# A change to a kernel

A Trainium2 kernel in raw Bass. Each change is traced through the code before it is run; then its result is given, and at the end why.

## The inputs

From the reference program:

~~~python
kernel_name = 'mk_seq_preln_d1_jaxref_r8_09df77'
_drawn_inputs = setup_inputs
def setup_inputs(seed: int=0):
    np.random.seed(seed)
    _w = jnp.asarray
    def _L0_attn_setup():
        import jax, jax.numpy as jnp
        import numpy as np
        HIDDEN = 512
        HEADS = 32
        D_K = HIDDEN // HEADS
        key = jax.random.key(seed)
        ks = jax.random.split(key, 5)
        scale = 1.0 / np.sqrt(HIDDEN)
        x = jax.random.normal(ks[0], (2, 256, HIDDEN), dtype=jnp.float32)
        w_q = jax.random.uniform(ks[1], (HIDDEN, HIDDEN), jnp.float32, -scale, scale)
        w_k = jax.random.uniform(ks[2], (HIDDEN, HIDDEN), jnp.float32, -scale, scale)
        w_v = jax.random.uniform(ks[3], (HIDDEN, HIDDEN), jnp.float32, -scale, scale)
        w_o = jax.random.uniform(ks[4], (HIDDEN, HIDDEN), jnp.float32, -scale, scale)
        return {'x': x, 'w_q': w_q, 'w_k': w_k, 'w_v': w_v, 'w_o': w_o}
    _L0_attn_in = _L0_attn_setup()
    def _L0_ffn_setup():
        import jax, jax.numpy as jnp
        import numpy as np
        import math
        SQRT7 = math.sqrt(7.0)
        EPS = 1e-05
        def int4_quant(x):
            beta = jnp.mean(jnp.abs(x), axis=-1, keepdims=True)
            x_q = jnp.clip(jnp.round(x * SQRT7 / (beta + EPS)), -8, 7)
            return x_q * (beta * SQRT7) / SQRT7
        def int8_quant(x):
            gamma = jnp.max(jnp.abs(x), axis=-1, keepdims=True)
            x_q = jnp.clip(jnp.round(x * 127.0 / (gamma + EPS)), -128, 127)
            return x_q * gamma / 127.0
        def bitlinear(x, w, scale):
            w_mean = jnp.mean(jnp.abs(w))
            w_q = jnp.clip(jnp.round(w / (w_mean + EPS)), -1.0, 1.0)
            w_eff = w_q * w_mean * scale
            return jnp.einsum('...i,oi->...o', x, w_eff)
        key = jax.random.key(seed)
        ks = jax.random.split(key, 4)
        H, I = (512, 1376)
        B, S = (2, 256)
        x = jax.random.normal(ks[0], (B, S, H), dtype=jnp.float32)
        w_gate = jax.random.uniform(ks[1], (I, H), jnp.float32, -1.0, 1.0) / np.sqrt(H)
        w_up = jax.random.uniform(ks[2], (I, H), jnp.float32, -1.0, 1.0) / np.sqrt(H)
        w_down = jax.random.uniform(ks[3], (H, I), jnp.float32, -1.0, 1.0) / np.sqrt(I)
        ones = jnp.ones((1,), jnp.float32)
        return {'x': x, 'w_gate': w_gate, 'w_up': w_up, 'w_down': w_down, 's_gate': ones, 's_up': ones, 's_down': ones}
    _L0_ffn_in = _L0_ffn_setup()
    _d = {'L0_attn_x': _L0_attn_in['x'], 'L0_attn_w_q': _L0_attn_in['w_q'], 'L0_attn_w_k': _L0_attn_in['w_k'], 'L0_attn_w_v': _L0_attn_in['w_v'], 'L0_attn_w_o': _L0_attn_in['w_o'], 'L0_ffn_w_gate': _L0_ffn_in['w_gate'], 'L0_ffn_w_up': _L0_ffn_in['w_up'], 'L0_ffn_w_down': _L0_ffn_in['w_down'], 'L0_ffn_s_gate': _L0_ffn_in['s_gate'], 'L0_ffn_s_up': _L0_ffn_in['s_up'], 'L0_ffn_s_down': _L0_ffn_in['s_down']}
    _x0 = _d['L0_attn_x']
    _d['L0_attn_x'] = jax.random.normal(jax.random.fold_in(jax.random.key(seed), 1), (2, 1024, 512), dtype=_x0.dtype)
    del _x0
    return _d
def setup_inputs(seed=0):
    import zlib
    import numpy as np
    out = dict(_drawn_inputs(seed))
    spreads = {}
    factors = {}
    for name, (base, spread) in spreads.items():
        noise = np.random.default_rng([zlib.crc32(name.encode()), seed]).standard_normal(out[name].shape)
        drawn = base * np.exp(spread * noise) if base else spread * noise
        out[name] = jnp.asarray(drawn.astype(out[name].dtype))
    for name, factor in factors.items():
        out[name] = (out[name] * factor).astype(out[name].dtype)
    return out
~~~

## The kernel

This version passes the check below. Parts that the changes do not touch are left out, as marked.

~~~python
from contextlib import ExitStack
import numpy as np
import concourse.bass as bass
from concourse import mybir
ALU = mybir.AluOpType
ACT = mybir.ActivationFunctionType
AX = mybir.AxisListType
F32 = mybir.dt.float32
BF16 = mybir.dt.bfloat16
FP16 = mybir.dt.float16
I32 = mybir.dt.int32
I16 = mybir.dt.int16
P = 128
BATCH, SEQ, HID = 2, 1024, 512
HEADS, DK = 32, 16
INTER = 1376
# ... lines 17 to 24 left out
BT = SEQ // P
KT = HID // P
SH = P // DK
SUPERS = BATCH * HEADS // SH
SPB = HEADS // SH
GH = 4
HALF = 512
KEYT = SEQ // P
STEPS = 4 * KEYT
EARLY_TRANSPOSES = {4: 8, 5: 10, 6: 12, 7: 14}
AHEAD = 16
SIDE = 64
PAIRS = SH // 2
ROWS = 3 * DK
AUG = ROWS + 2
AUX_HIGH, AUX_LOW = 32768.0, 8.0
HALF_RANGE = 32768.0
# ... lines 42 to 48 stand in the diff
WEIGHT_ROUNDS = (17, 22, 27)
JOBS = 4 * SUPERS
UNITS = 4 * SUPERS
# ... lines 52 to 58 stand in the diff
NORM_BANK = (7, 6, 3)
CHUNKS = ((0, 512), (512, 512), (1024, INTER - 1024))
NCH = len(CHUNKS)
WCOL = KT * INTER
DCOL = IT * HID
XRING = 8
TAIL = 16
def build(nc, x, wqT, wkT, wvT, woT, wgT, wuT, wdT, s_gate, s_up, s_down, out):
    ctx = ExitStack()
    with ctx:
        def sb(name, shape, dt):
            return ctx.enter_context(nc.sbuf_tensor(name, shape, dt))
        def sem(name):
            return ctx.enter_context(nc.semaphore(name))
        parts_d = nc.dram_tensor("parts_d", [SUPERS, 2, SH, 2, DK, SEQ], FP16, kind="Internal").ap()
        att_d = nc.dram_tensor("att_d", [BATCH, 2 * DK, SH, SPB, SEQ], F32, kind="Internal").ap()
        rden_d = nc.dram_tensor("rden_d", [BATCH, SH, SPB, SEQ], F32, kind="Internal").ap()
        XV = sb("XV", [P, 4, 4096], F32)
        QK = sb("QK", [P, 2, PAIRS, 2, SEQ], FP16)
        PB = sb("PB", [P, 3, GH, HALF], F32)
        spl = sb("spl", [P, 2, 3, HALF], FP16)
        qk32 = sb("qk32", [P, 2, HALF], F32)
        Vg = sb("Vg", [P, 2, KEYT, GH, 32], F32)
        wqk = sb("wqk", [P, 2, 2, KT, HID], FP16)
        wo = sb("wo", [P, KT, HID], F32)
        OS = sb("OS", [P, 2, HALF], F32)
        tg = sb("tg", [P, KT, INTER], FP16)
        tu = sb("tu", [P, KT, INTER], FP16)
        td = sb("td", [P, IT, HID], FP16)
        ident = sb("ident", [P, P], F32)
        identb = sb("identb", [P, P], BF16)
        identh = sb("identh", [P, P], FP16)
        ones = sb("ones", [P, P], F32)
# ... lines 92 to 99 left out
        nmb = sb("nmb", [P, 4, 2, 2, 2], FP16)
        nmT = sb("nmT", [2 * GH, 2, HALF], FP16)
# ... lines 102 to 109 left out
        wtot = sb("wtot", [P, 3], F32)
        wmean = sb("wmean", [P, 3], F32)
# ... lines 112 to 126 left out
        def xin(t):
            if t < 4:
                return PB[:, 0, t]
            if t < BT:
                return XV[:, 3, (t - 4) * HID:(t - 3) * HID]
            return XV[:, 2, (t - BT) * HID:(t - BT + 1) * HID]
        xnr = PB[:, 1]
        tern = [tg[:, :, :].rearrange("p k n -> p (k n)"), tu[:, :, :].rearrange("p k n -> p (k n)"),
                td[:, :, :].rearrange("p k n -> p (k n)")]
        QUARTERS = (INTER, INTER, DCOL // 4)
# ... lines 137 to 150 left out
        hin = XV[:, 3, 0:2 * INTER].rearrange("p (s n) -> p s n", s=2)
        rel = XV[:, 3, 2 * INTER:2 * INTER + 1024].rearrange("p (s n) -> p s n", s=2)
        xr = wqk[:, :, :, :, :].rearrange("p a b k n -> p (a b k n)").bitcast(F32).rearrange("p (t n) -> p t n", t=XRING)
        outt = PB[:, 1, 0:2]
        vgb = Vg[:, :, :, :, :].rearrange("p s k h d -> p (s k h d)").bitcast(BF16)
        xh16 = xh.bitcast(BF16).rearrange("p s (n two) -> p s n two", two=2)[:, :, :, 0]
        hin16 = hin.bitcast(BF16).rearrange("p s (n two) -> p s n two", two=2)[:, :, :, 0]
        xqT = vgb[:, 1024:2048].bitcast(FP16).rearrange("p (s k t) -> p s k t", s=2, k=KT)
        qiT = PB[:, 2].rearrange("p h n -> p (h n)").bitcast(FP16)[:, 0:2 * IT * P].rearrange(
            "p (s k t) -> p s k t", s=2, k=IT)
        wraw = [t[:, :, :].rearrange("p k n -> p (k n)").bitcast(F32)[:, 0:KT * HID].rearrange("p (k n) -> p k n", k=KT)
                for t in (td, tu)] + [wo[:, :, :]]
        wv = PB[:, 2].rearrange("p h n -> p (h n)").bitcast(FP16).rearrange("p (a k n) -> p a k n", a=2, k=KT)
        wpart = [wqk[:, 0], wqk[:, 1], wv]
        xparts = [XV[:, b, :].bitcast(FP16).rearrange("p (a k t) -> p a k t", a=2, k=KT) for b in range(BATCH)]
        crow = OS[0:1, :, :].bitcast(FP16).rearrange("p r n -> p (r n)").rearrange("p (r n) -> p r n", r=2)
        ps = ctx.enter_context(nc.psum_tensor("ps", [P, 8, 512], F32))
# ... lines 168 to 174 left out
        w_abs, w_tot, w_psum, w_fac, w_step = sem("w_abs"), sem("w_tot"), sem("w_psum"), sem("w_fac"), sem("w_step")
        w_round, w_min, w_tern = ([sem(f"{name}{w}") for w in range(3)] for name in ("w_round", "w_min", "w_tern"))
        s_psum3 = sem("s_psum3")
        job_psum, job_copy, job_split, spl_step = sem("job_psum"), sem("job_copy"), sem("job_split"), sem("spl_step")
# ... lines 179 to 187 left out
        rows_psum, rows_used = sem("rows_psum"), sem("rows_used")
        nm_in = [sem(f"nm_in{r}") for r in range(2)]
        st_psum, probs, av_done = sem("st_psum"), sem("probs"), sem("av_done")
        os_copy, os_out = sem("os_copy"), [sem(f"os_out{r}") for r in range(2)]
# ... lines 192 to 210 left out
        def first(n, limit):
            return isinstance(n, int) and n < limit
        def step_items(step):
            found = []
            for j in range(4):
                n = (step + AHEAD) * 4 + j
                found.append((n // SUP_ITEMS, n % SUP_ITEMS // UNIT_ITEMS, n % UNIT_ITEMS))
            return found
        def item_at(sup, unit, k):
# ... lines 220 to 234 stand in the diff
        def tile_bank(t):
            return t % 4 if t < BT else 6 + t % 2
        def pe_tile_transpose(pe, t):
            pe.wait_ge(xn_ready, t + 1)
            back = 4 if t < BT else 2
            if t == BT:
                pe.wait_ge(job_copy, JOBS_AHEAD)
            elif t >= back:
                pe.wait_ge(xt_copy, t - back + 1)
                pe.wait_ge(xl_ready, t - back + 1)
            for k in range(KT):
                last = nc.tensor.transpose(ps[:, tile_bank(t), k * P:(k + 1) * P], xnr[:, t % 4, k * P:(k + 1) * P], ident[:])
            last.then_inc(xt_psum, 1)
        PRODUCTS = ((0, 0), (0, 1), (1, 0))
        def pe_tile_values(pe, t, k):
# ... lines 250 to 254 left out
                    pe.wait_ge(xt_copy, t + 4)
                    pe.wait_ge(xl_ready, t + 4)
                if t >= 2:
                    pe.wait_ge(v_copy, t - 1)
            for m, (a, b) in enumerate(PRODUCTS):
                last = nc.tensor.matmul(ps[:, 4 + t % 2, :], xparts[t // BT][:, a, k, t % BT * P:(t % BT + 1) * P],
                                        wv[:, b, k, :], start=(k == 0 and m == 0), stop=(k == KT - 1 and m == 2))
            if k == KT - 1:
# ... lines 263 to 270 stand in the diff
            nc.tensor.matmul(ps[:, NORM_BANK[w], w:w + 1], ones[:], sqsum[:, w:w + 1], start=True, stop=True)\
                .then_inc(wn_psum, 1)
        def pe_job(pe, n, m):
            sup, qk, half = job_of(n)
# ... lines 275 to 282 stand in the diff
                    pe.wait_ge(w_low, 2 - qk)
                    pe.wait_ge(xt_copy, 4 + 4 * half)
                    pe.wait_ge(xl_ready, 4 + 4 * half)
                    if n >= 2:
                        pe.wait_ge(job_copy, n - 1)
            group = sup % SPB
            last = nc.tensor.matmul(ps[:, job_bank(n), :], wqk[:, qk, a, k, group * P:(group + 1) * P],
                                    xparts[sup // SPB][:, b, k, half * HALF:(half + 1) * HALF],
                                    start=(m == 0), stop=(m == 3 * KT - 1))
            if m == 3 * KT - 1:
                last.then_inc(job_psum, 1)
        def pe_scores(pe, sup, unit, k):
            qt, p, side, kh = item_of(k)
            set_, half = unit // 2, unit % 2
            at = item_at(sup, unit, k)
            if k == 0:
                if unit == 0:
                    pe.wait_ge(k_stack, sup * 64 + 64)
                if unit < 2:
                    pe.wait_ge(q_stack[half], sup * 64 + 64)
            if at < S_BANKS:
                pe.wait_ge(xt_copy, BT)
                pe.wait_ge(xl_ready, BT)
            else:
                pe.wait_ge(s_used, at - S_BANKS + 1)
            rows = slice(side * SIDE, side * SIDE + ROWS)
            nc.tensor.matmul(ps[:, at % S_BANKS, :],
# ... lines 310 to 325 stand in the diff
            last.then_inc(rows_psum, 1)
# ... lines 327 to 343 stand in the diff
        def pe_av(pe, sup, step):
            unit, kt = step // KEYT, step % KEYT
            set_, at = unit // 2, sup * 4 + unit
            pe.wait_ge(probs, sup * 4 * STEPS + (4 * step + 4))
# ... lines 348 to 393 stand in the diff
            for g in groups:
                if g == 0:
                    pe.wait_ge(att_ready, t + 1)
                    if t == 0:
                        pe.wait_ge(wo_in, 64)
                        pe.wait_ge(s_used, SUP_ITEMS * SUPERS)
                    elif t < BT:
# ... lines 401 to 403 left out
                last = nc.tensor.matmul(ps[:, out_bank(t), :], att[:, t % 2, g, :], wo[:, g, :],
                                        start=(g == 0), stop=(g == SPB - 1))
                if g == SPB - 1:
                    last.then_inc(o_psum, 1)
        def pe_xq_transpose(pe, t):
# ... lines 409 to 411 left out
            dst = ps[:, 1, :].bitcast(BF16)
            for k in range(KT):
                last = nc.tensor.transpose(dst[:, k * P:(k + 1) * P], xh16[:, t % 2, k * P:(k + 1) * P], identb[:])
            last.then_inc(xq_psum, 1)
        def pe_gate_up(pe, t, c):
# ... lines 417 to 419 left out
            for w, bank, done, used in ((tg, 2, g_psum, rel_ready), (tu, 4, u_psum, h_ready)):
                if n >= 2:
                    pe.wait_ge(used, n - 1)
                for k in range(KT):
                    last = nc.tensor.matmul(ps[:, bank + n % 2, 0:width], xqT[:, t % 2, k, :],
                                            w[:, k, at:at + width], start=(k == 0), stop=(k == KT - 1))
                last.then_inc(done, 1)
        def pe_inner_transpose(pe, t):
# ... lines 428 to 430 left out
            for k in (8, 9, 10, 0, 1, 2, 3, 4, 5, 6, 7):
                n = P if k < IT - 1 else ILAST
                dst = ps[:, 6, :].bitcast(BF16)[0:n, k * P:(k + 1) * P] if k < 8 else \
                    ps[:, 1, :].bitcast(BF16)[0:n, (k - 4) * P:(k - 3) * P]
                last = nc.tensor.transpose(dst, hin16[:, t % 2, k * P:k * P + n], identb[:])
                if k in (10, 7):
                    last.then_inc(qt_psum, 1)
        def pe_down(pe, t):
# ... lines 439 to 441 left out
            for k in range(IT):
                n = P if k < IT - 1 else ILAST
                last = nc.tensor.matmul(ps[:, 7, :], qiT[0:n, t % 2, k, :], td[0:n, k, :],
                                        start=(k == 0), stop=(k == IT - 1))
            last.then_inc(d_psum, 1)
# ... lines 447 to 449 left out
        def _(pe):
# ... lines 451 to 460 left out
            for n in range(JOBS_AHEAD):
                for m in range(3 * KT):
                    pe_job(pe, n, m)
# ... lines 464 to 467 left out
                if n == 3:
                    pe.wait_ge(s_in, 48)
                    nc.tensor.matmul(ps[:, 4, 0:3], ones[0:1, :], srow[:], start=True, stop=True).then_inc(s_psum3, 1)
            pe.wait_ge(ident_ok, 3)
            item = 0
            def items(n):
                for k in range(item, item + n):
                    pe_scores(pe, 0, k // UNIT_ITEMS, k % UNIT_ITEMS)
                return item + n
            for t in range(TILES):
# ... lines 478 to 480 left out
                for k in range(KT):
                    pe_tile_values(pe, t, k)
                    if k % 2 == 1:
                        item = items(2)
                        if item == 44:
                            pe_max_rows(pe, 0)
            for sup in range(SUPERS):
                pe_superunit(pe, sup, sup == SUPERS - 1)
            pe.wait_ge(os_copy, UNITS)
            pe.wait_ge(s_used, SUP_ITEMS * SUPERS)
            pe.wait_ge(rows_used, UNITS)
# ... lines 492 to 494 left out
            pe.wait_ge(w_fac, 3)
# ... lines 496 to 510 left out
        def act_tile_copy(act, t):
            b = t // BT
            act.wait_ge(xt_psum, t + 1)
            nc.scalar.activation(xparts[b][:, 0, :, t % BT * P:(t % BT + 1) * P],
                                 ps[:, tile_bank(t), :].rearrange("p (k t) -> p k t", k=KT), ACT.Copy, scale=X_SCALE)\
                .then_inc(xt_copy, 1)
        def act_value_copy(act, t):
# ... lines 518 to 520 left out
            nc.scalar.activation(XV[:, 3 - t // BT, t % BT * HID:(t % BT + 1) * HID], ps[:, 4 + t % 2, :], ACT.Copy,
                                 scale=vback[:, 1:2])\
                .then_inc(v_copy, 1)
        def act_job(act, n):
            act.wait_ge(job_psum, n + 1)
            if n >= 2:
                act.wait_ge(job_split, n - 1)
            nc.scalar.activation(qk32[:, n % 2, :], ps[:, job_bank(n), :], ACT.Copy,
                                 scale=1.0 / (X_SCALE * W_SCALE)).then_inc(job_copy, 1)
# ... lines 530 to 533 left out
        def act_weights(act, w, c, n):
            act.wait_ge(wn_scale, CHAIN.index(w) + 1)
            act.wait_ge(wn_sum, CHAIN.index(w) + 1)
            nc.scalar.activation(wpart[w][:, 0, :, c:c + n], wraw[w][:, :, c:c + n], ACT.Copy, scale=wscale[:, w:w + 1])\
# ... lines 538 to 541 left out
                act.wait_ge(w_low, 5)
            if w == 2 and q == 3:
                act.wait_ge(down_zero, 1)
            nc.scalar.activation(ternq(w, q), raw(w, q), ACT.Abs, accum_out=wsum[:, w, q:q + 1]).then_inc(w_abs, 1)
        exp_reg = nc.scalar.alloc_register("exp_reg")
        def act_exp(act, sup, step, i):
            n = sup * 4 * STEPS + 4 * step + i
            at = sup * STEPS + step
# ... lines 550 to 580 stand in the diff
                if last and step in (22, 24):
                    act_abs_x(act, (step - 22) // 2)
            if last:
                act_sums(act, UNITS - 1)
        def act_abs_x(act, t):
            act.wait_ge(xh_ready, t + 1)
            if t >= 4:
                act.wait_ge(xq_ready, t - 3)
            if t >= 1:
                act.wait_ge(x_abs, t)
            nc.scalar.activation(junk, xh[:, t % 2, :], ACT.Abs, scale=1.0 / HID,
                                 accum_out=bsum[:, t % 4:t % 4 + 1]).then_inc(x_abs, 1)
        def act_xq_copy(act, t):
# ... lines 594 to 596 left out
            nc.scalar.activation(xqT[:, t % 2].rearrange("p k t -> p (k t)"), ps[:, 1, :].bitcast(I16)[:, 0:HID],
                                 ACT.Copy, bias=-INT_BIAS).then_inc(xq_copy, 1)
        def act_gate(act, t, c):
# ... lines 600 to 603 left out
            nc.scalar.activation(rel[:, n % 2, 0:width], ps[:, 2 + n % 2, 0:width], ACT.Relu,
# ... lines 605 to 611 left out
        def act_inner_copy(act, t):
# ... lines 613 to 615 left out
            src = ps[:, 1, :].bitcast(I16)
            nc.scalar.activation(qiT[:, t % 2, 8:10, :].rearrange("p k t -> p (k t)"), src[:, 4 * P:6 * P],
                                 ACT.Copy, bias=-INT_BIAS)
            nc.scalar.activation(qiT[0:ILAST, t % 2, 10, :], src[0:ILAST, 6 * P:7 * P],
                                 ACT.Copy, bias=-INT_BIAS).then_inc(qt_copy, 1)
            act.wait_ge(qt_psum, t * 2 + 2)
            nc.scalar.activation(qiT[:, t % 2, 0:8, :].rearrange("p k t -> p (k t)"), ps[:, 6, :].bitcast(I16),
                                 ACT.Copy, bias=-INT_BIAS).then_inc(qt_copy, 1)
        @block.scalar
        def _(act):
# ... lines 626 to 638 left out
            act_job(act, 0)
            act_job(act, 1)
            act_weights(act, 2, 0, HID)
            act_job(act, 2)
            act_job(act, 3)
            act_weights(act, 1, 256, 256)
            act_job(act, 4)
            act_job(act, 5)
            act_weights(act, 0, 256, 256)
            for t in range(TILES):
# ... lines 649 to 652 left out
                if t == 11:
                    act_rows(act, 0)
# ... lines 655 to 679 left out
        def dve_stats(dve, j):
# ... lines 681 to 683 left out
            for r in range(4):
                last = nc.vector.bn_aggr(bag[:, r, :], bst[:, r, :])
            last.then_inc(stats, 1)
        def dve_normalise(dve, t):
# ... lines 688 to 692 left out
            nc.vector.tensor_scalar(xnr[:, t % 4, :], xin(t), bag[:, t % 4, 0:1], rstd[:, t % 4:t % 4 + 1],
                                    ALU.subtract, ALU.mult).then_inc(xn_ready, 1)
        def dve_tiles(dve, j):
            for r in range(4):
                dve_bn(dve, j * 4 + r)
            dve_stats(dve, j)
            for r in range(4):
                dve_normalise(dve, j * 4 + r)
        def dve_total(dve, w):
            dve.wait_ge(w_abs, 4 * w + 4)
# ... lines 703 to 709 stand in the diff
            nc.vector.tensor_tensor(wfac[:, w:w + 1], scal[:, w:w + 1], wmean[:, w:w + 1], ALU.mult)\
                .then_inc(w_step, 1)
            dve.wait_ge(w_step, 3 * w + 3)
            nc.vector.reciprocal(wrec[:, w:w + 1], wrec[:, w:w + 1]).then_inc(w_fac, 1)
        def dve_total_squares(dve, w):
            c = CHAIN.index(w)
            dve.wait_ge(wn_psum, c + 1)
            nc.vector.tensor_scalar(sqtot[:, w:w + 1], ps[:, NORM_BANK[w], w:w + 1], 1e-30, None, ALU.max).then_inc(wn_tot, 1)
        def dve_scales(dve, w):
            c = CHAIN.index(w)
            own = qkscale[:, w:w + 1]
            dve.wait_ge(wn_pow, c + 1)
            nc.vector.tensor_scalar(own, rnorm[:, w:w + 1], HALF_RANGE / float(np.sqrt(HID)), None, ALU.mult)\
# ... lines 723 to 726 left out
            nc.vector.tensor_scalar(wscale[:, w:w + 1], own, W_SCALE, None, ALU.mult).then_inc(wn_scale, 1)
        def dve_exp_scale(dve):
            nc.vector.tensor_tensor(expscale[:, 0:1], qkscale[:, 0:1], qkscale[:, 1:2], ALU.mult).then_inc(wn_step, 1)
# ... lines 730 to 732 left out
            nc.vector.tensor_scalar(expscale[:, 2:3], expscale[:, 1:2], 1.0 / float(np.sqrt(DK)), None, ALU.mult)\
                .then_inc(es_ready, 1)
        def dve_v_back(dve):
            dve.wait_ge(wn_scale, 3)
            nc.vector.tensor_scalar(vback[:, 0:1], wscale[:, 2:3], X_SCALE, None, ALU.mult).then_inc(wn_step, 1)
            dve.wait_ge(wn_step, 9)
            nc.vector.reciprocal(vback[:, 1:2], vback[:, 0:1]).then_inc(v_back, 1)
        def dve_weights(dve, w, c, n, order):
            dve.wait_ge(w_high, order)
            nc.vector.scalar_tensor_tensor(out=wpart[w][:, 1, :, c:c + n], in0=wraw[w][:, :, c:c + n], scalar=wscale[:, w:w + 1],
                                           in1=wpart[w][:, 0, :, c:c + n], op0=ALU.mult, op1=ALU.subtract).then_inc(w_low, 1)
        def dve_tile_rest(dve, t):
            dve.wait_ge(xt_copy, t + 1)
            high = xparts[t // BT][:, 0, :, t % BT * P:(t % BT + 1) * P]
            nc.vector.scalar_tensor_tensor(out=xparts[t // BT][:, 1, :, t % BT * P:(t % BT + 1) * P],
                                           in0=ps[:, tile_bank(t), :].rearrange("p (k t) -> p k t", k=KT), scalar=X_SCALE,
                                           in1=high, op0=ALU.mult, op1=ALU.subtract).then_inc(xl_ready, 1)
        def dve_max(dve, sup, unit, k):
            qt, p, side, kh = item_of(k)
            idx = qt * 4 + side * 2 + p
# ... lines 753 to 757 left out
            nc.vector.tensor_reduce(mx[:, v % 2, idx, kh:kh + 1], ps[:, at % S_BANKS, :], AX.X, ALU.max).then_inc(s_used, 1)
            if k == UNIT_ITEMS - 1:
                dve.wait_ge(s_used, at + 1)
                if v >= 2:
                    dve.wait_ge(nm_parts, v - 1)
                nc.vector.tensor_reduce(nm[:, v % 2, :], mx[:, v % 2, :, :], AX.X, ALU.max, negate=True).then_inc(nm_ready, 1)
        def dve_superunit(dve, sup, last):
            for step in range(STEPS):
                at, r = sup * 4 + step // KEYT, step % KEYT
# ... lines 767 to 773 stand in the diff
                        dve_max(dve, sup + a, u, k)
                if last and step == 0:
                    dve_reciprocal(dve, 0)
            if last:
                dve_tail(dve)
        def dve_tail(dve):
            nc.vector.tensor_scalar(wfd[:], wfac[:, 2:3], 1.0 / 127.0, None, ALU.mult).then_inc(scal_ok, 1)
            dve.wait_ge(scal_ok, 2)
            nc.vector.tensor_copy(gu[:, 0:2], wfac[:, 0:2]).then_inc(gu_step, 1)
            nc.vector.tensor_scalar(gu[:, 2:3], wfac[:, 1:2], -1.0, None, ALU.mult).then_inc(gu_step, 1)
# ... lines 784 to 798 left out
        def dve_x2(dve, t):
# ... lines 800 to 802 left out
            nc.vector.tensor_tensor(xs, ps[:, out_bank(t), :], xs, ALU.add).then_inc(x2_ready, 1)
# ... lines 804 to 812 left out
        def dve_quant(dve, t):
# ... lines 814 to 817 left out
            nc.vector.tensor_scalar(bq[:, s, 0:1], mean, frstd[:, t:t + 1], Q_EPS, ALU.mult, ALU.add).then_inc(q_step, 1)
# ... lines 819 to 821 left out
            nc.vector.tensor_scalar(agu[:, s, :], gu[:], mean, frstd[:, t:t + 1], ALU.mult, ALU.mult).then_inc(agu_ready, 1)
# ... lines 823 to 825 left out
            nc.vector.tensor_scalar(bq[:, s, 2:3], bq[:, s, 1:2], frstd[:, t:t + 1], SQRT7, ALU.mult, ALU.mult)\
                .then_inc(q_step, 1)
            dve.wait_ge(q_step, n + 3)
            nc.vector.tensor_scalar(xh[:, s, :], xh[:, s, :], bq[:, s, 2:3], MAGIC16, ALU.mult, ALU.add).then_inc(q_step, 1)
# ... lines 830 to 832 left out
        def dve_inner(dve, t, c):
# ... lines 834 to 839 left out
            nc.vector.tensor_tensor(chunk, ps[:, 4 + n % 2, 0:width], rel[:, n % 2, 0:width], ALU.mult).then_inc(h_ready, 1)
# ... lines 841 to 843 left out
        def dve_inner_scale(dve, t):
# ... lines 845 to 852 left out
            nc.vector.tensor_scalar(h[:, 0:1], top, agu[:, s, 2:3], Q_EPS, ALU.mult, ALU.add).then_inc(hm_step, 1)
            nc.vector.tensor_scalar(h[:, 3:4], top, agu[:, s, 2:3], wfd[:, 0:1], ALU.mult, ALU.mult).then_inc(hw_ready, 1)
# ... lines 855 to 857 left out
            nc.vector.tensor_scalar(h[:, 2:3], h[:, 1:2], agu[:, s, 1:2], 127.0, ALU.mult, ALU.mult).then_inc(hs_ready, 1)
        def dve_out(dve, t):
# ... lines 860 to 863 left out
            nc.vector.scalar_tensor_tensor(out=outt[:, t % 2, :], in0=ps[:, 7, :], scalar=hm[:, t % 2, 3:4],
                                           in1=xr[:, t % XRING, :], op0=ALU.mult, op1=ALU.add).then_inc(o_ready, 1)
# ... lines 866 to 868 left out
        def _(dve):
# ... lines 870 to 904 left out
            dve_weights(dve, 2, 0, HID, 3)
            dve.wait_ge(s_psum3, 1)
            nc.vector.tensor_copy(scal[:], ps[:, 4, 0:3]).then_inc(scal_ok, 1)
# ... lines 908 to 944 left out
        def cast(out_, in_):
            return nc.gpsimd.tensor_scalar(out_, in_, 1.0, 0.0, ALU.mult, ALU.add)
        def pool_split_job(pool, n):
            s = n % 2
            own_wait(pool, job_copy, n + 1)
# ... lines 950 to 954 left out
        def pool_split_max(pool, sup, unit):
# ... lines 956 to 964 left out
            nc.gpsimd.tensor_scalar(high, v, 1.0 / AUX_HIGH, 0.0, ALU.mult, ALU.add).then_inc(nm_step, 1)
            own_wait(pool, nm_step, n + 1)
            nc.gpsimd.tensor_scalar(w, high, AUX_HIGH, 0.0, ALU.mult, ALU.add).then_inc(nm_step, 1)
# ... lines 968 to 970 left out
            nc.gpsimd.tensor_scalar(low, w, 1.0 / AUX_LOW, 0.0, ALU.mult, ALU.add).then_inc(nm_parts, 1)
        def pool_values(pool, sup, set_, batch, group):
            if isinstance(batch, int):
                src = XV[:, 3 - batch, :].rearrange("p (k n) -> p k n", k=KEYT)
            else:
                flat = XV[:, 2:4, :].rearrange("p a n -> p (a n)")
                src = flat[:, bass.ds((1 - batch) * 4096, 4096)].rearrange("p (k n) -> p k n", k=KEYT)
            src = src[:, :, bass.ds(group * P + set_ * 64, 64)].rearrange("p k (h d) -> p k h d", h=GH)
            nc.gpsimd.tensor_copy(Vg[:, set_, :, :, 0:DK], src).then_inc(vg_ready, 1)
        def pool_ternary(pool, w, q):
            if q == 0:
                own_wait(pool, w_fac, w + 1)
            own_wait(pool, w_abs, 4 * w + 4)
            nc.gpsimd.tensor_scalar(raw(w, q), raw(w, q), wrec[:, w:w + 1], MAGIC, ALU.mult, ALU.add).then_inc(w_round[w], 1)
# ... lines 985 to 987 left out
            nc.gpsimd.tensor_scalar(ternq(w, q), raw(w, q), MAGIC, 1.0, ALU.subtract, ALU.mult).then_inc(w_tern[w], 1)
        def pool_superunit(pool, sup, batch, group, nbatch, ngroup, last):
            for step in range(0, STEPS, KEYT):
                at = sup * 4 + step // KEYT
                if at + 1 < UNITS:
                    pool_split_max(pool, (at + 1) // 4, (at + 1) % 4)
                if job_in(at - 1):
                    pool_split_job(pool, job_in(at - 1))
                if step == 0:
                    own_wait(pool, av_done, sup * STEPS)
                    pool_values(pool, sup, 1, batch, group)
                if step == 2 * KEYT and not last:
                    own_wait(pool, av_done, sup * STEPS + 16)
                    pool_values(pool, sup + 1, 0, nbatch, ngroup)
                if at == UNITS - 3:
# ... lines 1003 to 1008 left out
                if at == WEIGHT_ROUNDS[1] + 1:
                    own_wait(pool, w_tern[1], 4)
                    nc.gpsimd.memset(XV[ILAST:P, 3, 2 * DQ - HID:2 * DQ], 0.0).then_inc(down_zero, 1)
                    pool.wait_ge(down_zero, 1)
        def pool_att(pool, t):
# ... lines 1014 to 1024 left out
            nc.gpsimd.tensor_tensor(att[:, t % 2, :, :], num[b][:, :, at:at + P], rdn[:, b, :, at:at + P], ALU.mult)\
                .then_inc(att_ready, 1)
        def pool_rstd(pool, t):
            r = t % 4
            own_wait(pool, f_stats, t + 1)
            nc.gpsimd.tensor_scalar(vpe[:, r:r + 1], fbag[:, t, 1:2], LN_EPS, 1.0, ALU.add, ALU.mult).then_inc(f_var, 1)
# ... lines 1031 to 1033 left out
        def _(pool):
# ... lines 1035 to 1040 left out
            g.memset(ones[:], 1.0).then_inc(consts, 1)
# ... lines 1042 to 1044 left out
            def rstds(j):
                own_wait(pool, stats, j + 1)
                if not first(j, 1):
                    own_wait(pool, xn_ready, j * 4)
                g.tensor_scalar(vpe[:], bag[:, :, 1], LN_EPS, 1.0, ALU.add, ALU.mult).then_inc(var_ok, 1)
# ... lines 1050 to 1057 left out
            g.memset(Vg[:, :, :, :, :], 1.0).then_inc(vg_ones, 1)
# ... lines 1059 to 1062 left out
            def norm_root(w):
                own_wait(pool, wn_tot, CHAIN.index(w) + 1)
# ... lines 1065 to 1087 left out
        def sp_parts_out(sp, n):
            sup, qk, half = job_of(n)
            sp.wait_ge(job_split, n + 1)
            for part in range(2):
                dst = parts_d[sup, qk, :, part, :, half * HALF:(half + 1) * HALF]
                sp.dma_start(dst, spl[:, n % 2, part, :]).then_inc(parts_out[n % 2], 16)
        def sp_stack(sp, sup, qk, start, n, landed):
            heads = parts_d[sup, qk].rearrange("(p s) a d t -> s (a d) p t", s=2)
            for side in range(2):
                at = side * SIDE
                high, both = heads[side, 0:DK, :, start:start + n], heads[side, :, :, start:start + n]
                for first_row, src in ((0, high), (DK, both)) if qk == 0 else ((0, both), (2 * DK, high)):
                    rows = src.shape[0]
                    sp.dma_start(QK[at + first_row:at + first_row + rows, sup % 2, :, qk, start:start + n], src)\
                        .then_inc(landed, 16)
        def sp_stack_k(sp, sup):
            for r in range(2):
                sp.wait_ge(parts_out[r], sup * 64 + 32)
            if sup >= 2:
                sp.wait_ge(st_psum, (sup - 1) * 4 * STEPS)
            sp_stack(sp, sup, 1, 0, SEQ, k_stack)
        def sp_stack_q(sp, sup, half):
            sp.wait_ge(parts_out[half], sup * 64 + 64)
            sp_stack(sp, sup, 0, half * HALF, HALF, q_stack[half])
        def sp_aux_rows(sp, buf):
            sp.wait_ge(aux_set, 2)
            for side in range(2):
                for r in range(2):
                    row = side * SIDE + ROWS + r
                    sp.dma_start(QK[row:row + 1, buf, :, 1, :],
                                 crow[:, r, :].unsqueeze(1).broadcast_to([1, PAIRS, SEQ])).then_inc(aux_in, 16)
        def sp_max_rows(sp, at):
            sup, unit = at // 4, at % 4
            set_, half = unit // 2, unit % 2
            sp.wait_ge(rows_used, at + 1)
            for side in range(2):
                row = side * SIDE + ROWS
                sp.dma_start(QK[row:row + 2, sup % 2, 2 * set_:2 * set_ + 2, 0, half * HALF:(half + 1) * HALF],
                             nmT[side * GH:(side + 1) * GH, at % 2, :]).then_inc(nm_in[half], 16)
        def sp_sums_out(sp, at):
            unit, batch, group = at % 4, at // 4 // SPB, at // 4 % SPB
            gl, half = unit // 2, unit % 2
            dst = att_d[batch, :, gl * GH:(gl + 1) * GH, group, half * HALF:(half + 1) * HALF]
            sp.wait_ge(os_copy, at + 1)
            sp.dma_start(dst.rearrange("x h t -> h x t"), OS[:, at % 2, :]).then_inc(os_out[at % 2], 16)
        def sp_superunit(sp, sup, last):
            for unit in range(4):
                at = sup * 4 + unit
                n = job_in(at - 1)
# ... lines 1137 to 1140 left out
                if at + 1 < UNITS:
                    sp_max_rows(sp, at + 1)
                if unit == 0 and not last:
                    sp_stack_k(sp, sup + 1)
                if unit in (1, 2) and not last:
                    sp_stack_q(sp, sup + 1, unit - 1)
                if last:
                    if unit == 0:
                        sp_rden_out(sp, 0)
                        sp.wait_ge(st_psum, (SUPERS - 1) * 4 * STEPS)
                        sp_rdn_in(sp, 0)
                if at == UNITS - 5:
                    sp_tail_loads(sp)
                if at == UNITS - 3:
# ... lines 1155 to 1158 left out
            if last:
                sp_sums_out(sp, UNITS - 1)
# ... lines 1161 to 1184 left out
        def sp_weight_half(sp, w, h):
# ... lines 1186 to 1200 left out
            k0, off = c0 // HID, c0 % HID
            dst, src_k, c = XV[:, s, 0:half], k0, 0
            if off:
                sp.dma_start(dst[:, 0:HID - off], w[:, k0, off:HID]).then_inc(landed, 16)
                c, src_k = HID - off, k0 + 1
            n = min((half - c) // HID, IT - 1 - src_k)
            sp.dma_start(dst[:, c:c + n * HID].rearrange("p (k n) -> p k n", n=HID), w[:, src_k:src_k + n, :])\
                .then_inc(landed, 16)
            c, src_k = c + n * HID, src_k + n
            if src_k < IT - 1:
                sp.dma_start(dst[:, c:half], w[:, src_k, 0:half - c]).then_inc(landed, 16)
            else:
                sp.dma_start(dst[0:ILAST, c:half], wdT[(IT - 1) * P:, :]).then_inc(landed, 16)
# ... lines 1214 to 1264 left out
def kernel(**inputs):
# ... lines 1266 to 1268 left out
    arrays = {"x": np.ascontiguousarray(x.reshape(TOK, HID))}
# ... lines 1270 to 1276 left out
    out = nc.dram_tensor("out", (TOK, HID), F32, kind="ExternalOutput").ap()
    build(nc, out=out, **args)
    r = run_bass_kernel_spmd(nc, [arrays], core_ids=[0])
    return r.results[0]["out"].reshape(BATCH, SEQ, HID)
~~~

## The check

Each version is built for the chip and then run in the instruction-level simulator with its race detector on. The run must end, and the outputs must be finite and agree with the reference within bounds. A version can fail by a data race, a semaphore race, a deadlock, NaN or inf, wrong values, a read of memory that it has not written, or a refusal by the build. The simulator fills memory that was never written with NaN and refuses most reads of bytes that still belong to an earlier tile.

## Change 1, to the kernel above

~~~diff
--- before.py
+++ after.py
@@ -42,7 +42,10 @@
 EXPONENT = 0x7F800000
 IT = (INTER + P - 1) // P
 ILAST = INTER - (IT - 1) * P
-MEAN_BANK = (7, 6, 7)
+MEAN_BANK = 7
+LATE = 1
+ROWS_AT = 1
+UNIT_TILES = 4 * KEYT + 1
 WEIGHT_LOADS = (13, 18, 23)
 WEIGHT_SUMS = (14, 19, 24)
 WEIGHT_MEANS = (16, 21, 26)
@@ -52,7 +55,7 @@
 UNIT_ITEMS = 32
 SUP_ITEMS = 4 * UNIT_ITEMS
 JOBS_AHEAD = 6
-S_BANKS, T_BANK, T_BANKS, AV_BANK = 3, 3, 3, 6
+S_BANKS, T_BANK, T_BANKS, AV_BANK, JOB_BANK = 3, 3, 3, 6, 7
 X_SCALE = 1024.0
 W_SCALE = 16.0
 CHAIN = (1, 0, 2)
@@ -220,15 +223,18 @@
             return sup * SUP_ITEMS + unit * UNIT_ITEMS + k
         def item_of(k):
             return k // 8, k // 4 % 2, 1 - k % 2, k // 2 % 2
-        def av_bank(unit):
-            return AV_BANK + unit % 2
+        def tile_place(at, r, i):
+            return UNIT_TILES * at + 4 * r + i + (1 if r > ROWS_AT else 0)
+        def rows_place(at):
+            return tile_place(at - 1, ROWS_AT, 3) + 1
+        def rows_bank(at):
+            return JOB_BANK if at == 0 else tile_bank_of(rows_place(at))
+        def tile_bank_of(place):
+            return T_BANK + place % T_BANKS
         def job_of(n):
             return n // 4, 1 - n % 4 // 2, n % 2
         def job_bank(n):
-            return AV_BANK + (n + 1) % 2
-        def job_pieces(unit, r):
-            cuts = (0, 0, 0, 0, 3, 6, 8, 10, 12) if unit in WEIGHT_MEANS else (0, 0, 0, 2, 4, 6, 8, 10, 12)
-            return range(cuts[r], cuts[r + 1])
+            return AV_BANK + (n + 1) % 2 if n < JOBS_AHEAD else JOB_BANK
         def job_in(unit):
             n = unit + JOBS_AHEAD
             return n if 0 <= unit and n < JOBS else None
@@ -263,8 +269,8 @@
                 last.then_inc(v_psum, 1)
         def pe_mean(pe, w):
             pe.wait_ge(w_tot, w + 1)
-            pe.wait_ge(rows_used, WEIGHT_MEANS[w] + 2)
-            nc.tensor.matmul(ps[:, MEAN_BANK[w], 8 * w:8 * w + 1], ones[:], wtot[:, w:w + 1], start=True, stop=True)\
+            pe.wait_ge(job_copy, WEIGHT_MEANS[w] + JOBS_AHEAD)
+            nc.tensor.matmul(ps[:, MEAN_BANK, 8 * w:8 * w + 1], ones[:], wtot[:, w:w + 1], start=True, stop=True)\
                 .then_inc(w_psum, 1)
         def pe_norm(pe, w):
             pe.wait_ge(wn_sum, CHAIN.index(w) + 1)
@@ -275,8 +281,10 @@
             k, (a, b) = m // 3, PRODUCTS[m % 3]
             if m == 0:
                 if n >= JOBS_AHEAD:
-                    pe.wait_ge(rows_used, n - JOBS_AHEAD + 2)
+                    pe.wait_ge(job_copy, n)
                     pe.wait_ge(w_low, 5)
+                    if n == JOBS_AHEAD:
+                        pe.wait_ge(rows_used, 1)
                     if n - JOBS_AHEAD in WEIGHT_MEANS:
                         pe.wait_ge(w_step, 3 * WEIGHT_MEANS.index(n - JOBS_AHEAD) + 1)
                 else:
@@ -310,16 +318,24 @@
                              QK[rows, sup % 2, 2 * set_ + p, 0, half * HALF + qt * P:half * HALF + (qt + 1) * P],
                              QK[rows, sup % 2, 2 * set_ + p, 1, kh * HALF:(kh + 1) * HALF],
                              start=True, stop=True).then_inc(s_psum, 1)
+        def pe_tile_free(pe, place):
+            taken = place - T_BANKS
+            if taken < 0:
+                return
+            at, k = taken // UNIT_TILES, taken % UNIT_TILES
+            rows = 4 * ROWS_AT + 4
+            if k == rows and at + 1 < UNITS:
+                pe.wait_ge(rows_used, at + 2)
+            else:
+                pe.wait_ge(probs, 4 * KEYT * at + k - (1 if k > rows else 0) + 1)
         def pe_max_rows(pe, unit):
             pe.wait_ge(nm_parts, unit + 1)
             if unit == 0:
                 pe.wait_ge(xt_copy, TILES)
                 pe.wait_ge(xl_ready, TILES)
-            elif unit == 1:
-                pe.wait_ge(rows_used, 1)
             else:
-                pe.wait_ge(os_copy, unit - 1)
-            dst = ps[0:2 * GH, av_bank(unit + (1 if unit == 0 else 0)), :].bitcast(FP16)
+                pe_tile_free(pe, rows_place(unit))
+            dst = ps[0:2 * GH, rows_bank(unit), :].bitcast(FP16)
             for qt in range(4):
                 last = nc.tensor.transpose(dst[:, qt * P:(qt + 1) * P],
                                            nmb[:, qt, :, :, :].rearrange("p s a h -> p (s a h)"), identh[:])
@@ -327,17 +343,16 @@
         def pe_scoresT(pe, sup, step, i):
             unit, kt = step // KEYT, step % KEYT
             set_, half = unit // 2, unit % 2
-            side, p = i // 2, i % 2
-            n = sup * 4 * STEPS + 4 * step + i
+            side, p = i % 2, i // 2
+            place = tile_place(sup * 4 + unit, kt, i)
             if kt == 0 and i == 0:
                 pe.wait_ge(nm_in[half], sup * 64 + 32 * (set_ + 2))
                 if sup == 0 and unit == 0:
                     pe.wait_ge(aux_in, 128)
                     pe.wait_ge(v_copy, TILES)
-            if n >= T_BANKS:
-                pe.wait_ge(probs, n - T_BANKS + 1)
+            pe_tile_free(pe, place)
             rows = slice(side * SIDE, side * SIDE + AUG)
-            nc.tensor.matmul(ps[:, T_BANK + n % T_BANKS, :],
+            nc.tensor.matmul(ps[:, tile_bank_of(place), :],
                              QK[rows, sup % 2, 2 * set_ + p, 1, kt * P:(kt + 1) * P],
                              QK[rows, sup % 2, 2 * set_ + p, 0, half * HALF:(half + 1) * HALF],
                              start=True, stop=True).then_inc(st_psum, 1)
@@ -348,46 +363,127 @@
             if kt == 0:
                 if unit % 2 == 0:
                     pe.wait_ge(vg_ready, sup * 2 + (set_ + 1))
-                if job_in(at - 1):
-                    pe.wait_ge(job_copy, job_in(at - 1) + 1)
                 if at > 0:
-                    pe.wait_ge(rows_used, at + 1)
-                if at == WEIGHT_MEANS[2] + 1:
-                    pe.wait_ge(w_fac, 3)
+                    pe.wait_ge(os_copy, at)
             for h in range(GH):
-                last = nc.tensor.matmul(ps[32 * h:32 * h + 32, av_bank(at), :], Vg[:, set_, kt, h, :],
+                last = nc.tensor.matmul(ps[32 * h:32 * h + 32, AV_BANK, :], Vg[:, set_, kt, h, :],
                                         PB[:, (sup * STEPS + step) % 3, h, :], start=(kt == 0), stop=(kt == KEYT - 1))
             last.then_inc(av_done, 1)
         def pe_superunit(pe, sup, last):
-            def item(step, j):
-                ahead, unit, k = step_items(step)[j]
-                if not (last and ahead):
-                    pe_scores(pe, sup + ahead, unit, k)
             for step in range(STEPS):
                 at, r = sup * 4 + step // KEYT, step % KEYT
-                item(step, 0)
-                pe_scoresT(pe, sup, step, 0)
-                if job_in(at):
-                    for m in job_pieces(at, r):
-                        pe_job(pe, job_in(at), m)
-                item(step, 1)
-                item(step, 2)
-                pe_scoresT(pe, sup, step, 1)
-                pe_scoresT(pe, sup, step, 2)
-                if step > 0:
-                    pe_av(pe, sup, step - 1)
-                elif sup > 0:
-                    pe_av(pe, sup - 1, STEPS - 1)
-                item(step, 3)
-                pe_scoresT(pe, sup, step, 3)
+                def score(j):
+                    ahead, unit, k = step_items(step)[j]
+                    if not (last and ahead):
+                        pe_scores(pe, sup + ahead, unit, k)
+                def tile(i):
+                    pe_scoresT(pe, sup, step, i)
+                def values():
+                    if at * KEYT + r >= LATE:
+                        pe_av(pe, (at * KEYT + r - LATE) // STEPS, (at * KEYT + r - LATE) % STEPS)
+                def pieces(first, end):
+                    if job_in(at):
+                        for m in range(first, end):
+                            pe_job(pe, job_in(at), m)
+                def rows():
+                    if at + 1 < UNITS:
+                        pe_max_rows(pe, at + 1)
+                def means():
+                    if at in WEIGHT_MEANS:
+                        pe_mean(pe, WEIGHT_MEANS.index(at))
+                if r == 0:
+                    tile(0)
+                    tile(1)
+                    score(0)
+                    tile(2)
+                    score(1)
+                    score(2)
+                    values()
+                    score(3)
+                    tile(3)
+                    means()
+                elif r == 1:
+                    score(0)
+                    tile(0)
+                    pieces(0, 1)
+                    tile(1)
+                    score(1)
+                    values()
+                    score(2)
+                    tile(2)
+                    tile(3)
+                    score(3)
+                    rows()
+                elif r == 2:
+                    pieces(1, 3)
+                    score(0)
+                    tile(0)
+                    tile(1)
+                    score(1)
+                    pieces(3, 4)
+                    score(2)
+                    tile(2)
+                    tile(3)
+                    score(3)
+                    values()
+                elif r == 3:
+                    score(0)
+                    tile(0)
+                    tile(1)
+                    score(1)
+                    score(2)
+                    tile(2)
+                    values()
+                    score(3)
+                    tile(3)
+                elif r == 4:
+                    tile(0)
+                    score(0)
+                    pieces(4, 7)
+                    score(1)
+                    tile(1)
+                    score(2)
+                    tile(2)
+                    score(3)
+                    tile(3)
+                    values()
+                elif r == 5:
+                    tile(0)
+                    score(0)
+                    score(1)
+                    tile(1)
+                    tile(2)
+                    score(2)
+                    values()
+                    tile(3)
+                    score(3)
+                elif r == 6:
+                    score(0)
+                    tile(0)
+                    pieces(7, 9)
+                    tile(1)
+                    score(1)
+                    score(2)
+                    tile(2)
+                    values()
+                    tile(3)
+                    score(3)
+                elif r == 7:
+                    score(0)
+                    tile(0)
+                    tile(1)
+                    score(1)
+                    pieces(9, 12)
+                    tile(2)
+                    score(2)
+                    score(3)
+                    tile(3)
+                    values()
                 if last and step >= TAIL:
                     pe_attention_out(pe, (step - TAIL) // 2, range(step % 2 * 2, step % 2 * 2 + 2))
-                if r == 1 and at + 1 < UNITS:
-                    pe_max_rows(pe, at + 1)
-                if r == 2 and at in WEIGHT_MEANS:
-                    pe_mean(pe, WEIGHT_MEANS.index(at))
             if last:
-                pe_av(pe, sup, STEPS - 1)
+                for step in range(STEPS - LATE, STEPS):
+                    pe_av(pe, sup, step)
         def out_bank(t):
             return t % 2 if t < BT else 0
         def pe_attention_out(pe, t, groups=range(SPB)):
@@ -550,31 +646,31 @@
             act.wait_ge(st_psum, n + 1)
             if i == 0 and at >= 3:
                 act.wait_ge(av_done, at - 2)
-            nc.scalar.activation(PB[:, at % 3, 2 * (i % 2) + i // 2, :], ps[:, T_BANK + n % T_BANKS, :],
+            nc.scalar.activation(PB[:, at % 3, i, :], ps[:, tile_bank_of(tile_place(sup * 4 + step // KEYT, step % KEYT, i)), :],
                                  ACT.Exp, scale=exp_reg).then_inc(probs, 1)
         def act_sums(act, at):
             act.wait_ge(av_done, KEYT * (at + 1))
             act.wait_ge(os_out[at % 2], 16 * (at // 2 + 1))
-            nc.scalar.activation(OS[:, at % 2, :], ps[:, av_bank(at), :], ACT.Copy).then_inc(os_copy, 1)
+            nc.scalar.activation(OS[:, at % 2, :], ps[:, AV_BANK, :], ACT.Copy).then_inc(os_copy, 1)
         def act_rows(act, at):
             act.wait_ge(rows_psum, at + 1)
             act.wait_ge(nm_in[at % 2], 32 * (at // 2 + 1))
-            nc.scalar.activation(nmT[:, at % 2, :], ps[0:2 * GH, av_bank(at + (1 if at == 0 else 0)), :].bitcast(FP16)[:, 0:HALF],
+            nc.scalar.activation(nmT[:, at % 2, :], ps[0:2 * GH, rows_bank(at), :].bitcast(FP16)[:, 0:HALF],
                                  ACT.Copy).then_inc(rows_used, 1)
         def act_superunit(act, sup, last):
             for step in range(STEPS):
                 at, r = sup * 4 + step // KEYT, step % KEYT
-                if r == 2 and at + 1 < UNITS:
-                    act_rows(act, at + 1)
+                if r == 0 and job_in(at - 1):
+                    act_job(act, job_in(at - 1))
                 act_exp(act, sup, step, 0)
                 act_exp(act, sup, step, 1)
-                if r == 0 and job_in(at - 1):
-                    act_job(act, job_in(at - 1))
-                if r == 1 and at > 0:
+                act_exp(act, sup, step, 2)
+                if r == 0 and at > 0:
                     act_sums(act, at - 1)
-                act_exp(act, sup, step, 2)
                 act_exp(act, sup, step, 3)
-                if r in (3, 6):
+                if r == 1 and at + 1 < UNITS:
+                    act_rows(act, at + 1)
+                if r in (4, 6):
                     for w in range(3):
                         if at - WEIGHT_SUMS[w] in (0, 1):
                             act_abs(act, w, 2 * (at - WEIGHT_SUMS[w]) + r // 6)
@@ -703,7 +799,7 @@
             nc.vector.reduce_sum(wtot[:, w:w + 1], wsum[:, w, :], AX.X).then_inc(w_tot, 1)
         def dve_factor(dve, w):
             dve.wait_ge(w_psum, w + 1)
-            nc.vector.tensor_scalar(wmean[:, w:w + 1], ps[:, MEAN_BANK[w], 8 * w:8 * w + 1], 1.0 / (INTER * HID), None, ALU.mult)\
+            nc.vector.tensor_scalar(wmean[:, w:w + 1], ps[:, MEAN_BANK, 8 * w:8 * w + 1], 1.0 / (INTER * HID), None, ALU.mult)\
                 .then_inc(w_step, 1)
             dve.wait_ge(w_step, 3 * w + 1)
             nc.vector.tensor_scalar(wrec[:, w:w + 1], wmean[:, w:w + 1], Q_EPS, None, ALU.add).then_inc(w_step, 1)
@@ -767,7 +863,7 @@
                 if at in WEIGHT_MEANS:
                     if r == 0:
                         dve_total(dve, WEIGHT_MEANS.index(at))
-                    if r == 3:
+                    if r == 1:
                         dve_factor(dve, WEIGHT_MEANS.index(at))
                 for a, u, k in step_items(step):
                     if not (last and a):
~~~

### Trace

1. Hunks in order.
   - Constants: MEAN_BANK becomes 7. LATE, ROWS_AT, UNIT_TILES = 33 and JOB_BANK = 7 are new.
   - `av_bank` and `job_pieces` go. `tile_place`, `rows_place`, `rows_bank` and `tile_bank_of` come.
   - `job_bank` is 7 for n >= 6.
   - `pe_mean` waits on `job_copy`; `pe_job` waits on `job_copy` in place of `rows_used`.
   - `pe_tile_free` is new. `pe_max_rows` uses the T ring (banks 3-5).
   - `pe_scoresT` swaps side and p and takes its bank by place.
   - `pe_av` is fixed at bank 6 and waits `os_copy`.
   - `pe_superunit` is rewritten.
   - ACT: `act_exp`, `act_sums` and `act_rows` change banks, the order in `act_superunit` changes, and the abs steps move from 3 to 4.
   - DVE: the mean bank changes and `dve_factor` moves to r == 1.

2. Sizes. SUPERS = 2*32/8 = 8, so UNITS = JOBS = 32, STEPS = 32, KEYT = 8. A unit has 32 probability tiles plus one rows transpose, 33 places. Since 33 % 3 = 0, the bank is 3 + k % 3. Tiles of r = 0, 1 take k = 0..7, rows take k = 8 (`rows_place(at+1)` = 33*at + 8, bank 5), and r = 2 starts at k = 9. No place is shared.

3. Does `pe_tile_free` wait for the right reader?
   - Unit 0, places 0-2: returns. Place 3 waits probs 1, the reader of place 0.
   - Rows, place 8: taken 5, waits probs 6, tile index 5. Right.
   - Place 9: taken 6, probs 7. Place 10: probs 8.
   - Place 11 (r=2, i=2): taken 8, waits `rows_used` at+2. Counting unit 0's rows as 1, that is the rows of unit at+1. Right.
   - Place 12: taken 9, probs 32*at + 9, index 8. Right.
   - Next unit's place 0: taken k = 30 gives 32*at + 30, index 29. Right.
   - Last unit, place 11: no rows exist, so it waits probs 32*31 + 9, tile index 8, already issued. The true former user is index 5, so the wait covers more than needed.

4. Does ACT read the same bank? `act_exp` uses `tile_bank_of(tile_place(sup * 4 + step // KEYT, step % KEYT, i))`, the formula of PE. `st_psum` counts n in order, so PE must issue tiles 0,1,2,3 in each branch; all eight branches do. `act_rows` uses `rows_bank(at)`, the same as PE.

5. Head order. Before: side = i//2, p = i%2, PB slot 2p + side. Now side = i%2, p = i//2, slot i = 2p + side. The same head lands in the same slot. Adjacent tiles on different row tiles go to different banks, and reuse three places later waits for the reader.

6. First use of the banks. Rows of unit 0 go to bank 7, as before, after `xt_copy` 16 and `xl_ready` 16. Job 4 also used bank 7. Job 6 waits `job_copy` 6 and `rows_used` 1, which covers both. Bank 6 for the first `pe_av` held tile 14 and job 5. The TILES waits in `pe_max_rows` cover the first, and `job_copy` 6, waited before job 6 at r == 1, comes before `values()` there. The first T tile waits `v_copy` 16, which frees banks 4 and 5.

7. Jobs in one bank. In unit 1, r = 1, job 7 waits `job_copy` 7; ACT copies job 6 at r == 0 of unit 1. Pieces are 0-1, 1-3, 3-4, 4-7, 7-9, 9-12: all 12 once, in order, start at m = 0 and stop at 11. In bank 7 nothing intervenes between m = 0 and m = 11, because means come at r = 0 and rows sit in bank 5. No `start` clears this open group's bits; per the Trainium skill's PSUM page such clearing reaches only the matmul's own bank.

8. AV in a single bank. At kt = 0, `pe_av` waits `os_copy` at, i.e. units 0..at-1 copied. Is that a cycle? PE at r = 0 issues tiles 0-2, then the AV of the previous step, which needs only the previous step's probs. ACT does exp 0-2, then `act_sums(at-1)`, needing av_done 8*at. That AV is already issued. Then exp 3 runs. The kt = 0 AV comes at r = 1 after tile 1, whose waits are probs 32*at+3. No cycle. `act_sums` needs os_out of at-3, whose DMA waits only for earlier copies, though the printed `sp_superunit` leaves its exact place out.

9. PB ring of three. `act_exp` waits av_done at-2, so step at-3 is consumed. PE issues the AV of step s-1 in step s, every branch calls `values()` once, and the tail loop issues step 31. In r = 2, 4 and 7 the AV comes after tile 3, but exp 0 of step s needs only the AV of s-3, issued in s-2.

10. Rows on ACT. `act_rows(at+1)` follows exp 3 of r = 1; PE issues rows after tile 3 of r = 1. It needs `nm_parts` at+2, from pool at the unit's start, whose maxima are finished because scores run 16 steps (two units) ahead. The nmT slot waits `nm_in`, the DMA of rows at-1, released by `rows_used`, long past. PE's next dependence is tile 2 of r = 2. This is acyclic.

11. Means in bank 7. At unit 16, `pe_mean` waits `w_tot` 1 and `job_copy` 22: jobs 0..21 copied, the last by ACT at r = 0 of unit 16. DVE runs `dve_total` before its r = 0 maxima; abs sums come at units 14 and 15 with r//6 = 0 for r = 4 and 1 for r = 6, so q = 0..3. Then `dve_factor` at r = 1 waits `w_psum`, issued at the end of r = 0 after all four scores. PE's job 22 at r = 1 waits `w_step` 1, the DVE read. DVE gets there without any r = 1 score. Unit 21: `job_copy` 27, `w_step` 4, the same. Unit 26: `job_in(26)` = 32 is None and `job_copy` 32 is the full count. The next write of bank 7 is the tail's down product, after `pe.wait_ge(w_fac, 3)`. The removed w_fac wait in `pe_av` guarded a bank AV no longer uses.

12. Removed waits elsewhere. SP's reuse of QK rests on `st_psum`, unchanged in count. `act_job` now precedes exp 0; it needs the previous unit's last piece, issued before tile 2 of r = 7, and `job_split` of job n-2, split a unit or more earlier. K and Q stacks for sup+1 are still fed by jobs in the same units. Vg rewrites still wait `av_done`.

13. Old names. Every printed use of `av_bank`, `MEAN_BANK[w]` and `job_pieces` is replaced; left-out lines cannot be checked. Tail banks 2-5 open after `s_used`, `os_copy` and `rows_used` are full, and the last AVs waited all probs.

14. Weighing. No fault followed from any step. The riskiest new access is the rows transpose in bank 5 inside the probability ring, closed by `pe.wait_ge(rows_used, at + 2)` and by the probs wait on place 5. Second is the shared bank 7, closed by the `job_copy` and `w_step` waits. The forecast is a pass.

Verdict before the run: it passes the check (chance of passing: 90 in 100).

### Result

The version passed the check.

## Why change 1 passed

A near version deadlocked:

~~~text
DeadlockException: Deadlock detected!
simulate(): machine quiescent with 26 timeline(s) still parked — deadlock:
  core 0 I-12227: parked on SemWait { wait: SyncWait { sync_type: semaphore, id: 178, ant_name: Some("s_psum"), wait_mode: sem_ge_imm, wait_value: Some(582), wait_reg: None }, receive_overhead_ns: 7 }
  core 0 I-14594: parked on SemWait { wait: SyncWait { sync_type: semaphore, id: 180, ant_name: Some("nm_ready"), wait_mode: sem_ge_imm, wait_value: Some(19), wait_reg: None }, receive_overhead_ns: 8 }
[cut]
~~~

From that version to this one:

~~~diff
--- before.py
+++ after.py
@@ -864,5 +864,5 @@
                     if r == 0:
                         dve_total(dve, WEIGHT_MEANS.index(at))
-                    if r == 3:
+                    if r == 1:
                         dve_factor(dve, WEIGHT_MEANS.index(at))
                 for a, u, k in step_items(step):
~~~

The tightest point is unit 16 (likewise 21). `pieces(0, 1)` at r == 1 starts job 22, and `pe.wait_ge(w_step, 3 * WEIGHT_MEANS.index(n - JOBS_AHEAD) + 1)` asks for `w_step` 1, which `dve_factor` raises. PE and DVE each work in queue order, so DVE must reach that instruction without a score that PE issues after the wait. `if r == 1:` places `dve_factor` before the r == 1 maxima. From PE, DVE then needs only scores 576 to 579 (`s_psum` 580), all issued at r == 0, and `w_psum`, from `means()` at the end of r == 0.

With `if r == 3:` DVE must first take the r == 1 maxima. PE has issued score 580 (`score(0)`, count 581) and is held before `score(1)`, item 581. Its maximum needs `s_psum` 582, exactly the printed wait. Unit 18 of the maxima starts at item 576 and stays unfinished, so `nm_ready` 19 is parked too, likely in `pool_split_max`. PE's own park is in the cut part and is likely `w_step` 1.

The kernel before the change also had r == 3. There `cuts = (0, 0, 0, 0, 3, ...)` kept job 22 out until r == 3, when all scores of r = 0 to 2 were issued. The rule follows from the code's waits and the message.

On a chip. No chip run of this version is shown, and a pass in the simulator leaves that open.

The trace in hindsight. The forecast was right. Step 11 decided it: it places `means()` at r = 0, `dve_factor` before the r = 1 maxima and the `w_step` wait at r = 1, and notes "DVE gets there without any r = 1 score". The near version's message confirms that this is the condition that matters. Step 14 ranks bank 5 first and the shared bank 7, closed by the `job_copy` and `w_step` waits, second; the near version's deadlock shows the `w_step` wait to be a live risk. Recounted: 33 places a unit, rows at k = 8 in bank 5, `job_copy` 22, 27 and 32. Step 8 rested partly on left-out lines, the place of `sp_sums_out`; the result settles it for the simulator only.

To carry over. When pieces of a job with a wait at its head move to an earlier step, find the instruction that raises that semaphore and list what its engine must finish before it. None of that may depend on work that the waiting queue issues after the wait.
